# A change to a kernel

A Trainium2 kernel in raw Bass. Each change is traced through the code before it is run; then its result is given, and at the end why.

## The inputs

The reference program's inputs, by name, type and shape:

~~~text
x: float32 [128, 64, 128]
ctx_1024: float32 [128, 64, 128]
mask_BxSxS2_ik1: int32 [128, 64, 64]
L0_attn_Wq: float32 [128, 128]
L0_attn_Wk: float32 [128, 128]
L0_attn_Wv: float32 [128, 128]
L0_attn_Wo: float32 [128, 128]
L0_attn_norm_const: float32 [1, 16, 1, 1]
L0_xattn_Wq: float32 [128, 128]
L0_xattn_bq: float32 [128]
L0_xattn_Wk: float32 [128, 128]
L0_xattn_bk: float32 [128]
L0_xattn_Wv: float32 [128, 128]
L0_xattn_bv: float32 [128]
L0_xattn_Wo: float32 [128, 128]
L0_xattn_bo: float32 [128]
L0_ffn_w1: float32 [512, 128]
L0_ffn_conv_w: float32 [512, 1, 3]
L0_ffn_conv_b: float32 [512]
L0_ffn_w2: float32 [128, 512]
L1_attn_W_qkv: float32 [128, 384]
L1_attn_b_qkv: float32 [384]
L1_attn_A_qkv: float32 [128, 8]
L1_attn_B_qkv: float32 [8, 384]
L1_attn_W_proj: float32 [128, 128]
L1_attn_b_proj: float32 [128]
L1_attn_A_proj: float32 [128, 8]
L1_attn_B_proj: float32 [8, 128]
L1_xattn_Wq: float32 [16, 128, 8]
L1_xattn_Wk: float32 [16, 128, 8]
L1_xattn_Wv: float32 [16, 128, 8]
L1_xattn_Wu: float32 [128, 128]
L1_xattn_bu: float32 [128]
L1_ffn_router_w: float32 [128, 8]
L1_ffn_router_b: float32 [8]
L1_ffn_w1: float32 [8, 128, 1024]
L1_ffn_w2: float32 [8, 512, 128]
~~~

## The kernel

This version passes the check below. Parts that the changes do not touch are left out, as marked.

~~~python
from contextlib import ExitStack
from dataclasses import dataclass
import numpy as np
import concourse.bass as bass
from concourse import mybir
F32 = mybir.dt.float32
BF16 = mybir.dt.bfloat16
I32 = mybir.dt.int32
ALU = mybir.AluOpType
ACT = mybir.ActivationFunctionType
AX = mybir.AxisListType
P = 128
D = 128
S = 64
# ... lines 15 to 22 stand in the diff
F = 512
FC = F // P
X_FIRST = 8
CONV_BANK = 3
BSTEP = 32
BROWS = 2 * BSTEP + 1
E = 8
# ... lines 30 to 33 left out
C_ID, C_BLK, C_TRI, C_ONES, C_QM, C_KM, C_VM, C_IOTA = 0, 128, 256, 384, 512, 514, 522, 524
# ... lines 35 to 43 left out
GROUP = 8
XRING = 8
WRING = 4
TOTALS = 13
NO_TOKEN = 2.0 ** 20
def constants():
    c = np.zeros((P, C_N), np.float32)
    p = np.arange(P)
    c[:, C_ID:C_ID + P] = np.eye(P)
    c[:, C_BLK:C_BLK + P] = (p[:, None] // HD) == (p[None, :] // HD)
# ... lines 54 to 60 stand in the diff
    return c
class Core:
    def __init__(self, nc, nt):
        self.nc, self.nt, self.held = nc, nt, []
    def sem(self, name):
        self.held.append(self.nc.alloc_semaphore(name=name))
        return self.held[-1]
# ... lines 68 to 72 left out
def wait(eng, sem, value):
    if isinstance(value, int) and value <= 0:
        return
    eng.wait_ge(sem, value)
def pipeline(eng, nt, lead, body, unroll=1):
# ... lines 78 to 85 left out
def pipeline_pairs(eng, nt, lead, body, unroll=4):
# ... lines 87 to 94 left out
def pipeline_ring(eng, nt, lead, body, ring=RING):
# ... lines 96 to 103 left out
def pipeline_groups(eng, nt, lead, first, trail, body, group=GROUP):
# ... lines 105 to 114 left out
class Raw:
    def __init__(self, nc, ctx):
        def sb(name, shape, dt=F32):
            return ctx.enter_context(nc.sbuf_tensor(name, shape, dt))
# ... lines 119 to 173 left out
def prepare_linear(nc, k, a):
    with ExitStack() as ctx:
        def sb(name, shape, dt=F32):
            return ctx.enter_context(nc.sbuf_tensor(name, shape, dt))
# ... lines 178 to 218 left out
def prepare(nc, k, a):
    with ExitStack() as ctx:
        def sb(name, shape, dt=F32):
            return ctx.enter_context(nc.sbuf_tensor(name, shape, dt))
# ... lines 223 to 236 left out
        with nc.Block() as block:
# ... lines 238 to 251 left out
            def _(pe):
                pe.wait_ge(raw.loaded, raw.count)
                ident = k.const[:, C_ID:C_ID + P]
# ... lines 255 to 261 left out
                nc.tensor.matmul(pst[:, 6, 0:2], k.const[:, C_ONES:C_ONES + P], asum[:, :], start=True, stop=True).then_inc(s["total"], 1)
# ... lines 263 to 282 left out
            def _(dve):
                step = [0]
                order = k.sem("prep_dve_order")
# ... lines 286 to 337 left out
def layernorm_scale(nc, dve, k, n, ln, out, r=None, ready=None):
# ... lines 339 to 348 left out
def linear_attention(nc, k, a):
    with ExitStack() as ctx:
        def sb(name, shape, dt=F32):
            return ctx.enter_context(nc.sbuf_tensor("lin_" + name, shape, dt))
        def ps(name, w=512):
            return ctx.enter_context(nc.psum_tensor("lin_ps_" + name, [P, w], F32))
        ln = layernorm_memory(nc, k, ctx, "lin")
        xn = [sb(f"xn{i}", [P, D]) for i in range(2)]
# ... lines 357 to 363 left out
        at = sb("at", [P, P])
        ps_qkv = [ps("qkv0"), ps("qkv1")]
        ps_xt, ps_kv, ps_qt, ps_at, ps_y = (ps(n) for n in ("xt", "kv", "qt", "at", "y"))
# ... lines 367 to 369 left out
        nt = k.nt
        ident = k.const[:, C_ID:C_ID + P]
        def live(n):
            return not isinstance(n, int) or 0 <= n < nt
        with nc.Block() as block:
# ... lines 375 to 378 left out
            def _(dve):
# ... lines 380 to 387 left out
                def body(t, q):
# ... lines 389 to 412 left out
                    if live(t):
                        dve.wait_ge(s["y_done"], t + 1)
                        xs = k.x[:, col(t), :].rearrange("p a d -> p (a d)")
                        nc.vector.tensor_tensor(xs, xs, ps_y[:, 0:D], ALU.add).then_inc(s["x_done"], 1)
# ... lines 417 to 470 left out
            def _(pe):
                def body(t, q):
# ... lines 473 to 476 left out
                    if live(t + 2):
# ... lines 478 to 483 left out
                        nc.tensor.transpose(ps_qt[:, 0:P], qk[q][:, 0:D], ident).then_inc(s["kv_done"], 1)
                    if live(t + 4):
                        pe.wait_ge(s["xt_sb"], t + 5)
                        wait(pe, s["v_sb"], 2 * t + 6)
                        nc.tensor.matmul(ps_qkv[q][:, 0:3 * D], xt[q][:, :], k.w_lin[:, :], start=True, stop=True).then_inc(s["qkv_done"], 1)
                    if live(t):
                        pe.wait_ge(s["at_sb"], t + 1)
                        wait(pe, s["x_done"], t)
                        nc.tensor.matmul(ps_y[:, 0:D], at[:, :], k.w_lin_o[:, :], start=True, stop=True).then_inc(s["y_done"], 1)
# ... lines 493 to 516 left out
def softmax_attention(nc, k, tag, segs, after, between):
    with ExitStack() as ctx:
        def sb(name, shape, dt=F32):
            return ctx.enter_context(nc.sbuf_tensor(f"{tag}_{name}", shape, dt))
        def ps(name, w=512):
            return ctx.enter_context(nc.psum_tensor(f"{tag}_ps_{name}", [P, w], F32))
        ln = layernorm_memory(nc, k, ctx, tag)
        nt = k.nt
        last_seg = segs[-1]
        off = nt * (len(segs) - 1)
        total = nt * len(segs)
        cross, masked, route = last_seg.ctx_in is not None, last_seg.mask_in is not None, last_seg.route
        ctx_in, mask_in = last_seg.ctx_in, last_seg.mask_in
        xn = sb("xn", [P, D])
# ... lines 531 to 541 stand in the diff
        pt = sb("pt", [P, 1024])
        mx = sb("mx", [P, 16])
        ri = sb("ri", [P, NPAIR, 2])
        on = sb("on", [P, NPAIR, 2, HD])
        ot = sb("ot", [P, P])
        if masked:
            mi = sb("mi", [P, 2, S], I32)
            mb = sb("mb", [P, 2, S], BF16)
            twice = sb("twice", [P, 2, S], BF16)
        if route:
            xn2 = sb("route_xn", [P, D])
# ... lines 553 to 556 left out
            lg, lgb, eq, df, ex, cand, iota8, r1 = (sb("route_" + n, [P, GROUP, E]) for n in (
                "lg", "lgb", "eq", "df", "ex", "cand", "iota", "r1"))
            hotb = sb("route_hot", [P, GROUP, E], BF16)
            hs = sb("route_hot_sum", [P, E], BF16)
            trib = sb("route_tri", [P, 2, P], BF16)
            mx8, idx8, sm8, gate8, posf = (sb("route_" + n, [P, GROUP]) for n in ("mx", "idx", "sm", "gate", "posf"))
            rk = sb("route_rank", [P, GROUP * E + E])
            base, base0, cnt, ends, onee = (sb("route_" + n, [P, E]) for n in ("base", "base0", "cnt", "ends", "one"))
# ... lines 565 to 573 stand in the diff
                 "rstats", "rmv", "rve", "rpow", "rprod", "rshift", "rtail", "rxn", "rt_done", "l_done", "lg_sb", "order",
                 "ex_out", "ranks", "rk_sb", "scattered", "totals"] * route + ["ctx_in"] * cross + ["mask_in", "mb"] * masked
# ... lines 576 to 582 stand in the diff
            return t // nt if seg is None else seg
        def at(t, seg):
            return segs[number(t, seg)]
        def tile_of(t, seg):
            return t - nt * (min(max(t // nt, 0), len(segs) - 1) if seg is None else seg)
        def routed(t, seg):
            return route and (0 <= t - off < nt if seg is None else seg == len(segs) - 1)
        def grouped(t, seg):
            return route and (t - off >= GROUP + 2 if seg is None else seg == len(segs) - 1)
        def run(eng, body, middle, trail=GROUP - 1):
# ... lines 593 to 609 left out
            with eng.Fori(0, turns) as turn:
                for u in range(RING):
                    middle(turn * RING + (1 + u), (1 + u) % RING)
            for t in range(1 + RING * turns, nt - 6):
                middle(t, t % RING)
            for i in range(6):
                middle(nt - 6 + i, (nt - 6 + i) % RING)
                some(nt - 6 + i, nt - 5 + i, (nt, total))
            some(nt, nt + 3, (nt, total))
# ... lines 619 to 625 stand in the diff
                    if not isinstance(t, int) or 0 <= t + 5 < nt:
                        if not isinstance(t, int) or t + 5 > 0:
                            wait(sp, s["t_done"], t + before + 5)
                        elif before:
                            sp.wait_ge(s["t_done"], first)
                        sp.dma_start(cn[:, :], ctx_in[col(t + 5), :, :].rearrange("a p d -> p (a d)")).then_inc(s["ctx_in"], 16)
                    if masked and (not isinstance(t, int) or 0 <= t + 4 < nt):
                        wait(sp, s["mb"], t + 4)
# ... lines 634 to 640 left out
            def _(dve):
# ... lines 642 to 656 left out
                if masked:
                    for h2 in range(2):
                        rows = slice(S * h2, S * h2 + S)
                        nc.vector.tensor_copy(twice[rows, :, :], k.const[rows, C_ID + S * h2:C_ID + S * h2 + S].unsqueeze(1)
                                              .broadcast_to([S, 2, S]))
                if route:
# ... lines 663 to 667 left out
                    nc.vector.tensor_scalar(base0[:, :], k.const[:, C_IOTA:C_IOTA + E], float(REGION), None, ALU.mult)
                    nc.vector.tensor_scalar(base[:, :], k.const[:, C_IOTA:C_IOTA + E], float(REGION), None,
                                            ALU.mult).then_inc(s["consts"], 1)
                    dve.wait_ge(s["consts"], 3)
                mid.constants()
                def over(ap):
                    return ap.unsqueeze(2).broadcast_to([P, GROUP, E])
                def body(t, r, g, seg, span):
                    def live(x):
# ... lines 677 to 693 stand in the diff
                        o = ps_o[:, 0:NPAIR * 2 * VW].rearrange("p (g b c) -> p g b c", g=NPAIR, b=2)
                        nc.vector.reciprocal(ri[:, :, :], o[:, :, :, VW - 1]).then_inc(s["ri_done"], 1)
                    if live(t + 6):
                        if isinstance(t, int) and t in (nt - 6, nt + 1) and span[0] == nt:
                            dve.wait_ge(mid.s["x_done"], min(t, nt))
                        if isinstance(t, int) and t in (off - 6, off + 1):
                            dve.wait_ge(s["x_done"], t)
# ... lines 701 to 705 left out
                    if routed(t - 1, seg):
                        dve.wait_ge(s["rstats"], n)
                        wait(dve, s["rxn"], n - 2)
                    if live(t):
                        dve.wait_ge(s["ri_done"], t + 1)
                        wait(dve, s["ot_done"], t)
                        for h2 in range(2):
                            for b in range(2):
                                rows = slice(S * h2, S * h2 + S)
# ... lines 715 to 720 left out
                    if routed(t - 1, seg):
                        nc.vector.bn_aggr(mv2[(r + 1) % 2][:, :], rst[:, :]).then_inc(s["rmv"], 1)
                    if live(t + 3):
                        largest(0)
                        largest(1)
                        subtract(0)
                        subtract(1)
                    if live(t):
# ... lines 729 to 740 stand in the diff
                    if grouped(t, seg):
                        def after(n):
                            dve.wait_ge(s["order"], 16 * (g - 1) + n)
                        if r == 3:
                            dve.wait_ge(s["lg_sb"], g)
                            nc.vector.tensor_tensor(lgb[:, :, :], lg[:, :, :], k.router_b[:, :].unsqueeze(1).broadcast_to([P, GROUP, E]),
                                                    ALU.add).then_inc(s["order"], 1)
                            after(1)
                            nc.vector.tensor_reduce(mx8[:, :], lgb[:, :, :], axis=AX.X, op=ALU.max).then_inc(s["order"], 1)
                            after(2)
                            nc.vector.tensor_tensor(eq[:, :, :], lgb[:, :, :], over(mx8[:, :]), ALU.is_equal).then_inc(s["order"], 1)
                            nc.vector.tensor_tensor(df[:, :, :], lgb[:, :, :], over(mx8[:, :]), ALU.subtract).then_inc(s["order"], 1)
                        if r == 4:
                            after(4)
                            nc.vector.scalar_tensor_tensor(
                                cand[:, :, :].rearrange("p a e -> p (a e)"), eq[:, :, :].rearrange("p a e -> p (a e)"), -float(E),
                                iota8[:, :, :].rearrange("p a e -> p (a e)"), ALU.mult, ALU.add).then_inc(s["order"], 1)
                            after(5)
                            nc.vector.tensor_reduce(idx8[:, :], cand[:, :, :], axis=AX.X, op=ALU.min).then_inc(s["order"], 1)
                            after(6)
                            nc.vector.tensor_tensor(hotb[:, :, :], cand[:, :, :], over(idx8[:, :]), ALU.is_equal).then_inc(s["order"], 1)
                            after(7)
                            with nc.allow_low_precision("counts up to 8 are exact"):
                                nc.vector.tensor_reduce(hs[:, :], hotb[:, :, :].rearrange("p t e -> p e t"), axis=AX.X,
                                                        op=ALU.add).then_inc(s["order"], 1)
                        if r == 5:
                            dve.wait_ge(s["ex_out"], g)
                            nc.vector.tensor_reduce(sm8[:, :], ex[:, :, :], axis=AX.X, op=ALU.add).then_inc(s["order"], 1)
                            after(9)
                            nc.vector.reciprocal(gate8[:, :], sm8[:, :]).then_inc(s["order"], 1)
                        if r == 6:
                            dve.wait_ge(s["rk_sb"], g)
                            nc.vector.tensor_tensor(r1[:, :, :], rk[:, 0:GROUP * E].rearrange("p (t e) -> p t e", e=E),
                                                    base[:, :].unsqueeze(1).broadcast_to([P, GROUP, E]), ALU.add).then_inc(s["order"], 1)
                            after(11)
                            nc.vector.tensor_tensor(r1[:, :, :], r1[:, :, :], hotb[:, :, :], ALU.mult).then_inc(s["order"], 1)
                            nc.vector.tensor_tensor(base[:, :], base[:, :], rk[:, GROUP * E:], ALU.add).then_inc(s["order"], 1)
                            after(13)
                            nc.vector.tensor_reduce(posf[:, :], r1[:, :, :], axis=AX.X, op=ALU.add).then_inc(s["order"], 1)
                            after(14)
                            nc.vector.tensor_copy(k.xr[:, col(8 * (g - 1), GROUP), GATE], gate8[:, :]).then_inc(s["order"], 1)
                            nc.vector.tensor_copy(k.place[:, col(8 * (g - 1), GROUP)], posf[:, :]).then_inc(s["order"], 1)
                run(dve, body, mid.engines["dve"](dve))
                dve.wait_ge(s["x_done"], total)
# ... lines 785 to 808 left out
            def _(pool):
                pool.wait_ge(s["consts"], 3 if route else 2)
                pool.wait_ge(mid.s["consts"], 1)
                if route:
                    pool.wait_ge(k.zeroed, 16)
                def body(t, r, g, seg, span):
                    def live(x):
                        return not isinstance(x, int) or span[0] <= x < span[1]
                    n = t - off
                    if routed(t - 15, seg):
                        m = n - 15
                        pool.wait_ge(s["order"], 16 * (m // GROUP) + 16)
# ... lines 821 to 824 left out
                    if live(t + 6):
                        layernorm_rstd(nc, pool, t + 6, ln)
                        pool.wait_ge(ln["rstd"], t + 7)
                        nc.gpsimd.tensor_tensor(minus[:, 1:2], ln["mv"][:, 0:1], ln["r"][:, :], ALU.mult).then_inc(s["product"], 1)
                        pool.wait_ge(s["product"], t + 7)
                        nc.gpsimd.tensor_tensor(shift[:, :], minus[:, 0:1], minus[:, 1:2], ALU.mult).then_inc(s["shift"], 1)
                    if routed(t - 1, seg):
                        mv, sh = mv2[(r + 1) % 2], shift2[(r + 1) % 2]
                        pool.wait_ge(s["rmv"], n)
                        nc.gpsimd.tensor_tensor(ve2[:, :], mv[:, 1:2], ln["eps"][:, :], ALU.add).then_inc(s["rve"], 1)
                        pool.wait_ge(s["rve"], n)
                        nc.gpsimd.tensor_tensor(mv[:, 1:2], ve2[:, :], ln["half"][:, :], ALU.pow).then_inc(s["rpow"], 1)
                        pool.wait_ge(s["rpow"], n)
                        nc.gpsimd.tensor_tensor(pr2[:, :], mv[:, 0:1], mv[:, 1:2], ALU.mult).then_inc(s["rprod"], 1)
                        nc.gpsimd.tensor_copy(k.xr[:, n - 1, MEAN:RSTD + 1], mv[:, :]).then_inc(s["rtail"], 1)
                        pool.wait_ge(s["rprod"], n)
# ... lines 841 to 851 stand in the diff
                        xs = k.x[:, col(tile_of(t + 4, seg)), :].rearrange("p a d -> p (a d)")
                        nc.gpsimd.tensor_tensor(xs, xs, at(t + 4, seg).bo, ALU.add).then_inc(s["biased"], 1)
                run(pool, body, mid.engines["pool"](pool), 2 * GROUP - 1)
                if route:
                    pool.wait_ge(s["scattered"], 16 * nt)
            @block.scalar
            def _(act):
                act.wait_ge(s["consts"], 3 if route else 2)
                act.wait_ge(mid.s["consts"], 1)
                def body(t, r, g, seg, span):
                    def live(x):
                        return not isinstance(x, int) or span[0] <= x < span[1]
                    n = t - off
                    def exponentials(hf):
# ... lines 866 to 881 stand in the diff
                        k_in = ps_j[:, P:2 * P].rearrange("p (b q) -> p b q", b=2)
                        bias_k = at(t + 4, seg).bias_k
                        if bias_k is None:
# ... lines 885 to 891 stand in the diff
                                                 scale=qmask[:, h2:h2 + 1]).then_inc(s["q_sb"], 1)
                        for b in range(2):
                            rows = slice(S * b, S * b + S)
                            wait(act, s["av_done"], t + 1)
# ... lines 896 to 923 stand in the diff
                    if live(t + 6):
                        act.wait_ge(s["shift"], t + 7)
                        wait(act, s["t_done"], t + 6)
                        nc.scalar.activation(xn[:, :], k.x[:, col(tile_of(t + 6, seg)), :].rearrange("p a d -> p (a d)"), ACT.Identity,
                                             bias=shift[:, 0:1], scale=ln["r"][:, 0:1]).then_inc(ln["normed"], 1)
                    if routed(t - 1, seg):
                        q = (r + 1) % 2
                        nc.scalar.activation(xn2[:, :], k.x[:, col(n - 1), :].rearrange("p a d -> p (a d)"), ACT.Identity,
                                             bias=shift2[q][:, 0:1], scale=mv2[q][:, 1:2]).then_inc(s["rxn"], 1)
                run(act, body, mid.engines["act"](act))
            @block.tensor
            def _(pe):
                pe.wait_ge(s["consts"], 3 if route else 2)
                pe.wait_ge(mid.s["consts"], 1)
                if route:
                    pe.wait_ge(k.expert_weights, 48)
                def body(t, r, g, seg, span):
                    def live(x):
                        return not isinstance(x, int) or span[0] <= x < span[1]
# ... lines 943 to 952 stand in the diff
                            pe.wait_ge(mid.s["xt_sb"], nt)
                        if t == nt - 4:
                            pe.wait_ge(mid.s["g"], nt - 1)
                        if t == nt - 3:
# ... lines 957 to 963 stand in the diff
                        pe.wait_ge(s["q_sb"], 2 * t + 8)
                        wait(pe, s["sub_done"], 2 * t + 6)
# ... lines 966 to 1005 stand in the diff
                        wait(pe, s["v_sb"], 2 * t + 8)
                        nc.tensor.matmul(ps_j[:, P:2 * P], w[:, 1, :], xct[:, kv:kv + P], start=True, stop=True)
# ... lines 1008 to 1054 stand in the diff
    ln = layernorm_memory(nc, k, ctx, "ffn")
    nt = k.nt
    xr, xq, xd = (sb(n, [P, D]) for n in ("xr", "xq", "xd"))
    xn = [sb(f"xn{i}", [P, D]) for i in range(2)]
    shift = sb("ln_shift", [P, 1])
    minus = sb("ln_minus", [P, 2])
    xdt = [sb(f"xdt{i}", [P, 3, 2, S]) for i in range(RING)]
# ... lines 1062 to 1070 left out
    ps_xt, ps_h, ps_y = banks[0], banks[1:3], banks[4]
# ... lines 1072 to 1075 left out
    ident = k.const[:, C_ID:C_ID + P]
    def live(n):
        return not isinstance(n, int) or 0 <= n < nt
# ... lines 1079 to 1086 left out
    def on_dve(dve):
        def body(t, r):
            if isinstance(t, int) and t == -7:
                dve.wait_ge(left["x_done"], nt - 6)
            if isinstance(t, int) and t == 0:
                dve.wait_ge(left["x_done"], nt)
# ... lines 1093 to 1109 left out
            if live(t):
                dve.wait_ge(s["y_done"], t + 1)
                dve.wait_ge(s["r2"], t + 1)
                xs = k.x[:, col(t), :].rearrange("p a d -> p (a d)")
                nc.vector.scalar_tensor_tensor(xs, ps_y[:, 0:D], r2[:, col(t)], xs, ALU.mult, ALU.add).then_inc(s["x_done"], 1)
# ... lines 1115 to 1134 left out
    def on_pool(pool):
        def body(t, r):
            if live(t + 7):
                layernorm_rstd(nc, pool, t + 7, ln)
                pool.wait_ge(ln["rstd"], t + 8)
                nc.gpsimd.tensor_tensor(minus[:, 1:2], ln["mv"][:, 0:1], ln["r"][:, :], ALU.mult).then_inc(s["product"], 1)
                pool.wait_ge(s["product"], t + 8)
                nc.gpsimd.tensor_tensor(shift[:, :], minus[:, 0:1], minus[:, 1:2], ALU.mult).then_inc(s["shift"], 1)
            if live(t + 2):
                pool.wait_ge(s["step1"], t + 3)
                nc.gpsimd.tensor_tensor(r2[:, col(t + 2)], step[1][:, :], k.wscale[:, 1:2], ALU.mult).then_inc(s["r2"], 1)
        return body
    def on_act(act):
        def body(t, r):
            if live(t + 1):
                act.wait_ge(s["gqt_done"], t + 2)
                wait(act, s["y_done"], t + 1)
                nc.scalar.activation(gqt[:, :], ps_gq, ACT.Copy).then_inc(s["gqt_sb"], 1)
# ... lines 1153 to 1157 left out
            if live(t + 7):
                act.wait_ge(s["shift"], t + 8)
                wait(act, s["xr"], t + 6)
                nc.scalar.activation(xn[(r + 1) % 2][:, :], k.x[:, col(t + 7), :].rearrange("p a d -> p (a d)"), ACT.Identity,
                                     bias=shift[:, 0:1], scale=ln["r"][:, 0:1]).then_inc(ln["normed"], 1)
# ... lines 1163 to 1166 left out
            if live(t + 6):
                act.wait_ge(s["xq"], t + 7)
                wait(act, s["xt_done"], t + 6)
                nc.scalar.activation(xd[:, :], xq[:, :], ACT.Copy, scale=step[0][:, 0:1]).then_inc(s["xd"], 1)
            if live(t + 5):
                act.wait_ge(s["xt_done"], t + 6)
                wait(act, s["h_done"], t + 2)
                tokens = ps_xt[:, 0:P].rearrange("p (b q) -> p b q", b=2)
                nc.scalar.activation(xdt[(r + 1) % RING][:, 1, :, :], tokens, ACT.Copy)
                nc.scalar.activation(xdt[(r + 1) % RING][:, 0, :, 1:S], tokens[:, :, 0:S - 1], ACT.Copy)
                nc.scalar.activation(xdt[(r + 1) % RING][:, 2, :, 0:S - 1], tokens[:, :, 1:S], ACT.Copy).then_inc(s["xt_sb"], 1)
        return body
    def on_pe(pe):
        def body(t, r):
            if isinstance(t, int) and t == -5:
                pe.wait_ge(left["xct_sb"], nt)
            if isinstance(t, int) and t == -3:
                pe.wait_ge(left["k_sb"], nt)
                pe.wait_ge(left["q_sb"], 2 * nt)
                pe.wait_ge(left["v_sb"], 2 * nt)
            if isinstance(t, int) and t == -2:
                pe.wait_ge(left["sub_done"], 2 * nt)
            if isinstance(t, int) and t == -1:
                pe.wait_ge(left["pt_sb"], 2 * nt)
            if isinstance(t, int) and t == 0:
                pe.wait_ge(left["x_done"], nt)
            if live(t):
                pe.wait_ge(s["gqt_sb"], t + 1)
                wait(pe, s["x_done"], t)
                for c in range(FC):
                    last = nc.tensor.matmul(ps_y[:, 0:D], gqt[:, c * P:(c + 1) * P], k.w2t[:, c, :],
                                            start=c == 0, stop=c == FC - 1)
                last.then_inc(s["y_done"], 1)
# ... lines 1200 to 1214 left out
            if live(t + 5):
                pe.wait_ge(s["xd"], t + 6)
                wait(pe, s["xt_sb"], t + 5)
                nc.tensor.transpose(ps_xt[:, 0:P], xd[:, :], ident).then_inc(s["xt_done"], 1)
        return body
    return Between(constants, {"dve": on_dve, "pool": on_pool, "act": on_act, "pe": on_pe}, s)
def experts(nc, k, ctx, block, scattered, totals, banks, out, w1):
    nt = k.nt
    ne = nt + E - 1
    def sb(name, shape, dt=F32):
        return ctx.enter_context(nc.sbuf_tensor("exp_" + name, shape, dt))
    xg = [sb(f"xg{i}", [P, R]) for i in range(XRING)]
    w1b = [sb(f"w1b{i}", [P, 2 * F]) for i in range(WRING)]
    xn = sb("xn", [P, D])
# ... lines 1229 to 1234 left out
    ps_g, ps_u, ps_y, ps_t = banks[0:2], banks[2:4], banks[4:6], banks[6]
# ... lines 1236 to 1240 left out
    def live(n):
        return not isinstance(n, int) or 0 <= n < ne
    @block.sync
    def _(sp):
        sp.wait_ge(totals, TOTALS)
        def weights(t, r, free=0):
            e = sp.value_load(k.owner[0:1, col(t)], min_val=0, max_val=E - 1)
            wait(sp, s["up_done"], free)
            sp.dma_start(w1b[r % WRING][:, :], w1[bass.ds(e, 1), :, :].rearrange("one d f -> d (one f)")
                         ).then_inc(s[f"w_in{r % WRING}"], 16)
# ... lines 1251 to 1326 left out
                nc.tensor.transpose(ps_t[:, 0:P], xn[:, :], k.const[:, C_ID:C_ID + P]).then_inc(s["t_done"], 1)
# ... lines 1328 to 1350 left out
def decoder(nc, a, out):
    nt = a["x"].shape[0] // 2
    with ExitStack() as ctx:
        def sb(name, shape, dt=F32):
            return ctx.enter_context(nc.sbuf_tensor(name, shape, dt))
# ... lines 1356 to 1358 left out
        k.const = sb("const_sb", [P, C_N])
# ... lines 1360 to 1373 left out
        k.router_w = sb("router_w", [P, E])
# ... lines 1375 to 1422 left out
~~~

## The check

Each version is built for the chip and then run in the instruction-level simulator with its race detector on. The run must end, and the outputs must be finite and agree with the reference within bounds. A version can fail by a data race, a semaphore race, a deadlock, NaN or inf, wrong values, a read of memory that it has not written, or a refusal by the build. The simulator fills memory that was never written with NaN and refuses most reads of bytes that still belong to an earlier tile.

## Change 1, to the kernel above

~~~diff
--- before.py
+++ after.py
@@ -15,8 +15,8 @@
 H = 16
 HD = D // H
 NPAIR = H // 2
-NPH = NPAIR // 2
-HALF = P // 2
+QUARTER = P // 4
+NPQ = NPAIR // 4
 RING = 4
 VW = 2 * HD + 1
 VPAD = 96 - 2 * VW
@@ -54,7 +54,7 @@
     c[:, C_TRI:C_TRI + P] = p[:, None] < p[None, :]
     c[:, C_ONES:C_ONES + P] = 1.0
     c[:, C_QM:C_QM + 2] = (p[:, None] // HD % 2 == np.arange(2)[None, :]) * (1.0 / np.sqrt(np.float32(HD)))
-    c[:, C_KM:C_KM + NPH] = p[:, None] // (2 * HD) % NPH == np.arange(NPH)[None, :]
+    c[:, C_KM:C_KM + NPQ] = p[:, None] // (2 * HD) % NPQ == np.arange(NPQ)[None, :]
     c[:, C_VM:C_VM + 2] = (p[:, None] // S) == np.arange(2)[None, :]
     c[:, C_IOTA:C_IOTA + N_IOTA] = np.arange(N_IOTA)[None, :]
     c[:, C_TOKEN:C_TOKEN + N_TILES] = np.arange(N_TILES)[None, :] * P + p[:, None]
@@ -531,11 +531,11 @@
         shift = sb("ln_shift", [P, 1])
         minus = sb("ln_minus", [P, 2])
         cn = sb("cn", [P, D]) if cross else None
-        xct = sb("xct", [P, 3 * P])
+        xcts = [sb(f"xct{i}", [P, 3 * P]) for i in range(2)]
         qm = sb("qm", [P, 2, 2, S])
         qb = sb("qb", [P, len(segs), 2])
         kt = sb("kt", [P, 2, S])
-        km = sb("km", [P, 2, NPH, S])
+        km = sb("km", [P, 2, NPQ, S])
         vb = [sb(f"vb{i}", [P, NPAIR * 2 * VW + VPAD]) for i in range(RING)]
         vbv = [v[:, 0:NPAIR * 2 * VW].rearrange("p (g b c) -> p g b c", g=NPAIR, b=2) for v in vb]
         pr = [sb(f"pr{i}", [P, 1024]) for i in range(2)]
@@ -565,9 +565,14 @@
             ne = k.nt + E - 1
             ge = sb("route_ge", [1, ne, E])
             own = sb("route_own", [1, 2, ne])
-        ps_s = ctx.enter_context(nc.psum_tensor(f"{tag}_ps_s", [P, 2, 512], F32))
-        ps_pt = [ps("pt0"), ps("pt1")]
-        ps_m, ps_j, ps_o, ps_y = ps("m"), ps("j"), ps("o"), ps("y")
+        ps_s = ctx.enter_context(nc.psum_tensor(f"{tag}_ps_s", [P, 4, 512], F32))
+        ps_pt, ps_m, ps_j, ps_o = ps("pt"), ps("m"), ps("j"), ps("o")
+        ps_y = ps_m[:, 3 * P:4 * P]
+        o_w = NPAIR * 2 * VW
+        ps_ot = ps_o[:, o_w:o_w + P]
+        ps_l = ps_o[:, o_w + P:o_w + P + GROUP * E]
+        rank_w = GROUP * E
+        ps_r = ps_j[:, 3 * P:3 * P + rank_w + E]
         names = ["consts", "product", "shift", "t_done", "xct_sb", "ot_done", "ot_sb", "proj_done", "q_sb", "k_sb", "km_done", "v_sb",
                  "s_done", "max_done", "sub_done", "exp_done", "pt_done", "pt_sb", "av_done", "ri_done", "on_done", "y_done",
                  "biased", "x_done"] + [
@@ -576,7 +581,7 @@
         s = {n: k.sem(f"{tag}_{n}") for n in names}
         ident = k.const[:, C_ID:C_ID + P]
         qmask = k.const[:, C_QM:C_QM + 2]
-        kmask = k.const[:, C_KM:C_KM + NPH]
+        kmask = k.const[:, C_KM:C_KM + NPQ]
         vmask = k.const[:, C_VM:C_VM + 2]
         av_w = 2 * VW + VPAD
         def number(t, seg):
@@ -619,7 +624,7 @@
             loop(nt + 3, 2 * nt - 6, 1)
             some(2 * nt - 6, total + trail, (nt, total))
         with nc.Block() as block:
-            mid = between(nc, k, ctx, block, [ps_m[:, :], ps_j[:, :], ps_s[:, 0, :], ps_pt[1][:, :], ps_y[:, :]], s)
+            mid = between(nc, k, ctx, block, [ps_m[:, :], ps_j[:, :], ps_s[:, 0, :], ps_pt[:, :], ps_o[:, :]], s)
             @block.sync
             def _(sp):
                 def body(t, before, first, masked):
@@ -677,17 +682,17 @@
                         return not isinstance(x, int) or span[0] <= x < span[1]
                     n = t - off
                     def scores_of(hf):
-                        return ps_s[:, hf, :].rearrange("p (c x) -> p c x", x=S)
+                        return ps_s[:, 2 * hf:2 * hf + 2, 0:256].rearrange("p j (c x) -> p j c x", x=S)
                     def largest(hf):
-                        dve.wait_ge(s["s_done"], 2 * t + 7 + hf)
-                        nc.vector.tensor_reduce(mx[:, 8 * hf:8 * hf + 8], scores_of(hf), axis=AX.X,
+                        dve.wait_ge(s["s_done"], 4 * t + 14 + 2 * hf)
+                        nc.vector.tensor_reduce(mx[:, 8 * hf:8 * hf + 8].rearrange("p (j c) -> p j c", j=2), scores_of(hf), axis=AX.X,
                                                 op=ALU.max).then_inc(s["max_done"], 1)
                     def subtract(hf):
                         dve.wait_ge(s["max_done"], 2 * t + 7 + hf)
                         wait(dve, s["pt_done"], 2 * t + 3 + hf)
                         nc.vector.tensor_tensor(
-                            pr[(r + 3) % 2][:, 512 * hf:512 * hf + 512].rearrange("p (c x) -> p c x", x=S), scores_of(hf),
-                            mx[:, 8 * hf:8 * hf + 8].unsqueeze(2).broadcast_to([P, 8, S]),
+                            pr[(r + 3) % 2][:, 512 * hf:512 * hf + 512].rearrange("p (j c x) -> p j c x", j=2, x=S), scores_of(hf),
+                            mx[:, 8 * hf:8 * hf + 8].rearrange("p (j c) -> p j c", j=2).unsqueeze(3).broadcast_to([P, 2, 4, S]),
                             ALU.subtract).then_inc(s["sub_done"], 1)
                     if live(t):
                         dve.wait_ge(s["av_done"], t + 1)
@@ -729,12 +734,12 @@
                         dve.wait_ge(s["biased"], t + 1)
                         dve.wait_ge(s["y_done"], t + 1)
                         xs = k.x[:, col(tile_of(t, seg)), :].rearrange("p a d -> p (a d)")
-                        nc.vector.tensor_tensor(xs, xs, ps_y[:, 0:D], ALU.add).then_inc(s["x_done"], 1)
+                        nc.vector.tensor_tensor(xs, xs, ps_y, ALU.add).then_inc(s["x_done"], 1)
                     if routed(t, seg):
                         dve.wait_ge(s["x_done"], t + 1)
                     if masked and live(t + 4) and at(t + 4, seg).mask_in is not None:
                         dve.wait_ge(s["mask_in"], 32 * (n + 5))
-                        wait(dve, s["s_done"], 2 * t + 8)
+                        wait(dve, s["s_done"], 4 * t + 16)
                         nc.vector.tensor_scalar(mb[:, :, :], mi[:, :, :], 0.0, MASKED, ALU.is_equal, ALU.mult).then_inc(s["mb"], 1)
                     if routed(t, seg):
                         nc.vector.bn_stats(rst[:, :], k.x[:, col(n), :].rearrange("p a d -> p (a d)")).then_inc(s["rstats"], 1)
@@ -841,11 +846,11 @@
                         nc.gpsimd.tensor_tensor(sh[:, :], minus[:, 0:1], pr2[:, :], ALU.mult).then_inc(s["rshift"], 1)
                     if live(t + 4):
                         pool.wait_ge(s["k_sb"], t + 5)
-                        wait(pool, s["s_done"], 2 * t + 8)
+                        wait(pool, s["s_done"], 4 * t + 16)
                         for b in range(2):
                             last = nc.gpsimd.tensor_tensor(
-                                km[:, b, :, :], kt[:, b, :].unsqueeze(1).broadcast_to([P, NPH, S]),
-                                kmask.unsqueeze(2).broadcast_to([P, NPH, S]), ALU.mult)
+                                km[:, b, :, :], kt[:, b, :].unsqueeze(1).broadcast_to([P, NPQ, S]),
+                                kmask.unsqueeze(2).broadcast_to([P, NPQ, S]), ALU.mult)
                         last.then_inc(s["km_done"], 1)
                     if live(t + 4):
                         pool.wait_ge(ln["normed"], t + 5)
@@ -866,16 +871,28 @@
                         act.wait_ge(s["sub_done"], 2 * t + 7 + hf)
                         c = pr[(r + 3) % 2][:, 512 * hf:512 * hf + 512]
                         nc.scalar.activation(c, c, ACT.Exp).then_inc(s["exp_done"], 1)
+                    def weights(hf):
+                        act.wait_ge(s["pt_done"], 2 * t + 3 + hf)
+                        wait(act, s["av_done"], t + 1)
+                        nc.scalar.activation(pt[:, 512 * hf:512 * hf + 512], ps_pt[:, :], ACT.Copy).then_inc(s["pt_sb"], 1)
                     if live(t + 1):
-                        for hf in range(2):
-                            act.wait_ge(s["pt_done"], 2 * t + 3 + hf)
-                            wait(act, s["av_done"], t + 1)
-                            nc.scalar.activation(pt[:, 512 * hf:512 * hf + 512], ps_pt[hf][:, :],
-                                                 ACT.Copy).then_inc(s["pt_sb"], 1)
+                        weights(0)
+                    lo = 0 if live(t + 5) else 2 * P
+                    hi = 3 * P if routed(t - 2, seg) else 2 * P if live(t + 5) and at(t + 5, seg).ctx_in is not None else P
+                    if live(t + 5):
+                        act.wait_ge(s["t_done"], t + 6)
+                    if routed(t - 2, seg):
+                        act.wait_ge(s["rt_done"], n - 1)
+                    if hi > lo:
+                        nc.scalar.activation(xcts[(r + 1) % 2][:, lo:hi], ps_m[:, lo:hi], ACT.Copy).then_inc(s["xct_sb"], 1)
                     if live(t):
                         act.wait_ge(s["ot_done"], t + 1)
                         wait(act, s["y_done"], t)
-                        nc.scalar.activation(ot[:, :], ps_y[:, P:2 * P], ACT.Copy).then_inc(s["ot_sb"], 1)
+                        nc.scalar.activation(ot[:, :], ps_ot, ACT.Copy).then_inc(s["ot_sb"], 1)
+                    if grouped(t, seg) and r == 3:
+                        act.wait_ge(s["l_done"], 8 * g)
+                        wait(act, s["order"], 16 * (g - 2) + 1)
+                        nc.scalar.activation(lg[:, :, :].rearrange("p t e -> p (t e)"), ps_l, ACT.Copy).then_inc(s["lg_sb"], 1)
                     if live(t + 4):
                         act.wait_ge(s["proj_done"], t + 5)
                         wait(act, s["km_done"], t + 4)
@@ -885,7 +902,10 @@
                             nc.scalar.activation(kt[:, :, :], k_in, ACT.Copy).then_inc(s["k_sb"], 1)
                         else:
                             nc.scalar.activation(kt[:, :, :], k_in, ACT.Identity, bias=bias_k).then_inc(s["k_sb"], 1)
-                        wait(act, s["s_done"], 2 * t + 8)
+                    if live(t + 1):
+                        weights(1)
+                    if live(t + 4):
+                        wait(act, s["s_done"], 4 * t + 16)
                         q_in = ps_j[:, 0:P].rearrange("p (b q) -> p b q", b=2)
                         for h2 in range(2):
                             nc.scalar.activation(qm[:, :, h2, :], q_in, ACT.Identity, bias=qb[:, number(t + 4, seg), h2:h2 + 1],
@@ -896,28 +916,15 @@
                             nc.scalar.activation(vbv[r % RING][rows, :, b, 0:2 * HD],
                                                  ps_j[rows, 2 * P:3 * P].rearrange("p (g c) -> p g c", g=NPAIR),
                                                  ACT.Copy).then_inc(s["v_sb"], 1)
-                    if grouped(t, seg) and r == 2:
-                        act.wait_ge(s["l_done"], 8 * g)
-                        wait(act, s["order"], 16 * (g - 2) + 1)
-                        nc.scalar.activation(lg[:, :, :].rearrange("p t e -> p (t e)"), ps_j[:, 3 * P:3 * P + GROUP * E],
-                                             ACT.Copy).then_inc(s["lg_sb"], 1)
+                    if grouped(t, seg) and r == 5:
+                        act.wait_ge(s["ranks"], g)
+                        nc.scalar.activation(rk[:, :], ps_r, ACT.Copy).then_inc(s["rk_sb"], 1)
                     if live(t + 3):
                         exponentials(0)
                         exponentials(1)
                     if grouped(t, seg) and r == 4:
                         act.wait_ge(s["order"], 16 * (g - 1) + 4)
                         nc.scalar.activation(ex[:, :, :], df[:, :, :], ACT.Exp).then_inc(s["ex_out"], 1)
-                    lo = 0 if live(t + 5) else 2 * P
-                    hi = 3 * P if routed(t - 2, seg) else 2 * P if live(t + 5) and at(t + 5, seg).ctx_in is not None else P
-                    if live(t + 5):
-                        act.wait_ge(s["t_done"], t + 6)
-                    if routed(t - 2, seg):
-                        act.wait_ge(s["rt_done"], n - 1)
-                    if hi > lo:
-                        nc.scalar.activation(xct[:, lo:hi], ps_m[:, lo:hi], ACT.Copy).then_inc(s["xct_sb"], 1)
-                    if grouped(t, seg) and r == 5:
-                        act.wait_ge(s["ranks"], g)
-                        nc.scalar.activation(rk[:, :], ps_m[:, 3 * P:3 * P + GROUP * E + E], ACT.Copy).then_inc(s["rk_sb"], 1)
                     if routed(t - 1, seg):
                         act.wait_ge(s["rshift"], n)
                         wait(act, s["rt_done"], n - 1)
@@ -943,10 +950,10 @@
                     n = t - off
                     def weights_t(hf):
                         pe.wait_ge(s["exp_done"], 2 * t + 3 + hf)
-                        wait(pe, s["pt_sb"], 2 * t + 1 + hf)
+                        wait(pe, s["pt_sb"], 2 * t + 2 + hf)
                         for i in range(4):
                             c = 512 * hf + P * i
-                            last = nc.tensor.transpose(ps_pt[hf][:, P * i:P * i + P], pr[(r + 1) % 2][:, c:c + P], ident)
+                            last = nc.tensor.transpose(ps_pt[:, P * i:P * i + P], pr[(r + 1) % 2][:, c:c + P], ident)
                         last.then_inc(s["pt_done"], 1)
                     if isinstance(t, int) and span[0] == nt:
                         if t == nt - 5:
@@ -957,7 +964,6 @@
                             pe.wait_ge(mid.s["g"], nt)
                         if t == nt - 1:
                             pe.wait_ge(mid.s["gqt_sb"], nt)
-                        if t == nt:
                             pe.wait_ge(mid.s["x_done"], nt)
                     if live(t + 3):
                         pe.wait_ge(s["km_done"], t + 4)
@@ -966,40 +972,57 @@
                         mask = at(t + 3, seg).mask_in is not None
                         if mask:
                             pe.wait_ge(s["mb"], n + 4)
-                            for hf in range(2):
-                                rows = slice(HALF * hf, HALF * hf + HALF)
-                                nc.tensor.matmul(ps_s[:, hf, :].rearrange("p (g c) -> p g c", g=4),
+                            for j in (0, 2, 1, 3):
+                                rows = slice(S * (j // 2), S * (j // 2) + S)
+                                nc.tensor.matmul(ps_s[:, j, 0:256].rearrange("p (g c) -> p g c", g=NPQ),
                                                  twice[rows, :, :].rearrange("p h c -> p (h c)"),
-                                                 mb[rows, :, :].rearrange("p b c -> p (b c)").unsqueeze(1).broadcast_to([S, 4, P]),
+                                                 mb[rows, :, :].rearrange("p b c -> p (b c)").unsqueeze(1).broadcast_to([S, NPQ, P]),
                                                  start=True, stop=False)
                         for b in range(2):
-                            for hf in range(2):
-                                rows = slice(HALF * hf, HALF * hf + HALF)
+                            for j in range(4):
+                                rows = slice(QUARTER * j, QUARTER * j + QUARTER)
                                 last = nc.tensor.matmul(
-                                    ps_s[:, hf, :].rearrange("p (g b c) -> p g b c", g=4, b=2)[:, :, b, :],
+                                    ps_s[:, j, 0:256].rearrange("p (g b c) -> p g b c", g=NPQ, b=2)[:, :, b, :],
                                     qm[rows, b, :, :].rearrange("p h c -> p (h c)"), km[rows, b, :, :],
                                     start=not mask, stop=not mask or b == 1)
                                 if b == 1:
                                     last.then_inc(s["s_done"], 1)
                     if live(t + 1):
                         weights_t(0)
-                        weights_t(1)
+                    if live(t + 5):
+                        pe.wait_ge(ln["normed"], t + 6)
+                        wait(pe, s["xct_sb"], t + 5)
+                        wait(pe, s["x_done"], t)
+                        last = nc.tensor.transpose(ps_m[:, 0:P], xn[:, :], ident)
+                        if at(t + 5, seg).ctx_in is not None:
+                            pe.wait_ge(s["ctx_in"], 16 * (t + 6 - (nt if isinstance(t, int) and t + 5 >= off else 0)))
+                            last = nc.tensor.transpose(ps_m[:, P:2 * P], cn[:, :], ident)
+                        last.then_inc(s["t_done"], 1)
+                    if routed(t - 2, seg):
+                        pe.wait_ge(s["rxn"], n - 1)
+                        wait(pe, s["xct_sb"], t + 5)
+                        wait(pe, s["x_done"], min(t, total))
+                        nc.tensor.transpose(ps_m[:, 2 * P:3 * P], xn2[:, :], ident).then_inc(s["rt_done"], 1)
                     if live(t):
                         pe.wait_ge(s["on_done"], t + 1)
-                        wait(pe, s["x_done"], t)
-                        nc.tensor.transpose(ps_y[:, P:2 * P], on[:, :, :, :].rearrange("p g h d -> p (g h d)"),
+                        nc.tensor.transpose(ps_ot, on[:, :, :, :].rearrange("p g h d -> p (g h d)"),
                                             ident).then_inc(s["ot_done"], 1)
-                    if routed(t - 3, seg):
-                        pe.wait_ge(s["xct_sb"], t + 5)
-                        wait(pe, s["v_sb"], 2 * min(t + 4, total) if isinstance(t, int) else 2 * t + 8)
-                        if r == 3:
-                            wait(pe, s["lg_sb"], g - 1 if isinstance(t, int) and n < 2 * GROUP else g)
-                        slot = 3 * P + E * ((r + 5) % GROUP)
-                        nc.tensor.matmul(ps_j[:, slot:slot + E], xct[:, 2 * P:3 * P], k.router_w[:, :], start=True,
-                                         stop=True).then_inc(s["l_done"], 1)
+                    if grouped(t, seg) and r == 5:
+                        pe.wait_ge(s["order"], 16 * (g - 1) + 8)
+                        wait(pe, s["v_sb"], 2 * min(t + 4, total))
+                        nc.tensor.matmul(ps_r[:, 0:rank_w], trib[:, 0, :], hotb[:, :, :].rearrange("p t e -> p (t e)"),
+                                         start=True, stop=False)
+                        for d in range(1, GROUP):
+                            nc.tensor.matmul(ps_r[:, d * E:rank_w], trib[:, 1, :],
+                                             hotb[:, 0:GROUP - d, :].rearrange("p t e -> p (t e)"), start=False, stop=d == GROUP - 1)
+                        nc.tensor.matmul(ps_r[:, rank_w:rank_w + E], trib[:, 1, :], hs[:, :], start=True,
+                                         stop=True).then_inc(s["ranks"], 1)
+                    if r == 6 and grouped(t, seg):
+                        wait(pe, s["rk_sb"], g)
                     if live(t + 4):
                         w = at(t + 4, seg).w
                         kv = P if at(t + 4, seg).ctx_in is not None else 0
+                        xct = xcts[r % 2]
                         pe.wait_ge(s["xct_sb"], t + 5)
                         wait(pe, s["k_sb"], t + 4)
                         wait(pe, s["q_sb"], 2 * t + 8)
@@ -1008,47 +1031,34 @@
                         nc.tensor.matmul(ps_j[:, 0:P], w[:, 0, :], xct[:, 0:P], start=True, stop=True)
                         nc.tensor.matmul(ps_j[:, 2 * P:3 * P], xct[:, kv:kv + P], w[:, 2, :], start=True,
                                          stop=True).then_inc(s["proj_done"], 1)
-                    if grouped(t, seg) and r == 5:
-                        pe.wait_ge(s["order"], 16 * (g - 1) + 8)
-                        wait(pe, s["xct_sb"], min(t + 5, total + 7) if isinstance(t, int) else t + 5)
-                        width = GROUP * E
-                        nc.tensor.matmul(ps_m[:, 3 * P:3 * P + width], trib[:, 0, :], hotb[:, :, :].rearrange("p t e -> p (t e)"),
-                                         start=True, stop=False)
-                        for d in range(1, GROUP):
-                            nc.tensor.matmul(ps_m[:, 3 * P + d * E:3 * P + width], trib[:, 1, :],
-                                             hotb[:, 0:GROUP - d, :].rearrange("p t e -> p (t e)"), start=False, stop=d == GROUP - 1)
-                        nc.tensor.matmul(ps_m[:, 3 * P + width:3 * P + width + E], trib[:, 1, :], hs[:, :], start=True,
-                                         stop=True).then_inc(s["ranks"], 1)
-                    if r == 6 and grouped(t, seg):
-                        wait(pe, s["rk_sb"], g)
-                    if live(t + 5):
-                        pe.wait_ge(ln["normed"], t + 6)
-                        wait(pe, s["xct_sb"], t + 5)
-                        last = nc.tensor.transpose(ps_m[:, 0:P], xn[:, :], ident)
-                        if at(t + 5, seg).ctx_in is not None:
-                            pe.wait_ge(s["ctx_in"], 16 * (t + 6 - (nt if isinstance(t, int) and t + 5 >= off else 0)))
-                            last = nc.tensor.transpose(ps_m[:, P:2 * P], cn[:, :], ident)
-                        last.then_inc(s["t_done"], 1)
-                    if routed(t - 2, seg):
-                        pe.wait_ge(s["rxn"], n - 1)
-                        wait(pe, s["xct_sb"], t + 5)
-                        nc.tensor.transpose(ps_m[:, 2 * P:3 * P], xn2[:, :], ident).then_inc(s["rt_done"], 1)
+                    if live(t + 1):
+                        weights_t(1)
                     if live(t):
                         pe.wait_ge(s["ot_sb"], t + 1)
-                        wait(pe, s["x_done"], t)
-                        nc.tensor.matmul(ps_y[:, 0:D], ot[:, :], at(t, seg).w[:, 3, :], start=True, stop=True).then_inc(s["y_done"], 1)
+                        if live(t + 5) or routed(t - 2, seg):
+                            pe.wait_ge(s["xct_sb"], t + 6)
+                        nc.tensor.matmul(ps_y, ot[:, :], at(t, seg).w[:, 3, :], start=True, stop=True).then_inc(s["y_done"], 1)
+                    if routed(t - 3, seg):
+                        pe.wait_ge(s["xct_sb"], t + 5)
+                        if r == 3 and grouped(t, seg):
+                            wait(pe, s["lg_sb"], g)
+                        slot = E * ((r + 5) % GROUP)
+                        nc.tensor.matmul(ps_l[:, slot:slot + E], xcts[r % 2][:, 2 * P:3 * P], k.router_w[:, :], start=True,
+                                         stop=True).then_inc(s["l_done"], 1)
                     if live(t + 1):
-                        pe.wait_ge(s["pt_sb"], 2 * t + 4)
                         pe.wait_ge(s["v_sb"], 2 * t + 4)
                         wait(pe, s["on_done"], t + 1)
-                        for g in range(NPAIR):
-                            last = nc.tensor.matmul(ps_o[:, 2 * VW * g:2 * VW * g + av_w], pt[:, P * g:P * g + P],
-                                                    vb[(r + 1) % RING][:, 2 * VW * g:2 * VW * g + av_w], start=True, stop=True)
+                        for i in range(NPAIR):
+                            if i % 4 == 0:
+                                pe.wait_ge(s["pt_sb"], 2 * t + 3 + i // 4)
+                            width = av_w if i + 1 < NPAIR else 2 * VW
+                            last = nc.tensor.matmul(ps_o[:, 2 * VW * i:2 * VW * i + width], pt[:, P * i:P * i + P],
+                                                    vb[(r + 1) % RING][:, 2 * VW * i:2 * VW * i + width], start=True, stop=True)
                         last.then_inc(s["av_done"], 1)
                 run(pe, body, mid.engines["pe"](pe))
             if after is not None:
                 after(nc, k, ctx, block, s["scattered"], s["totals"],
-                      [ps_s[:, 0, :], ps_s[:, 1, :], ps_pt[0][:, :], ps_pt[1][:, :], ps_o[:, :], ps_y[:, :], ps_j[:, :]])
+                      [ps_s[:, 0, :], ps_s[:, 1, :], ps_s[:, 2, :], ps_s[:, 3, :], ps_pt[:, :], ps_o[:, :], ps_j[:, :]])
 def bit_ffn(nc, k, ctx, block, banks, left):
     def sb(name, shape, dt=F32):
         return ctx.enter_context(nc.sbuf_tensor("ffn_" + name, shape, dt))
~~~

### Trace

1. Hunks in order.
 - Constants: `NPH`/`HALF` become `NPQ = 2`, `QUARTER = 32`, and the `C_KM` mask narrows to 2 columns.
 - SBUF: `xct` becomes `xcts[2]`, `km` becomes [P,2,2,64].
 - PSUM: `ps_s` takes 4 banks, and `ps_pt`, `ps_m`, `ps_j`, `ps_o` one each. `ps_y` moves into `ps_m` 384:512, `ps_ot` and `ps_l` into `ps_o`, `ps_r` into `ps_j`.
 - `between` gets banks m, j, s0, pt, o.
 - DVE: scores are read over two banks, and `s_done` counts four per tile.
 - Pool: the `km` width and `s_done` values change.
 - ACT: `weights(0)` and `weights(1)` are split, the `xct` copy moves earlier, `lg` moves to r == 3, and `rk` reads `ps_j`.
 - PE: one `ps_pt`, four row tiles, transposes moved earlier, ranks before projections, router logits after y, and narrower last AV.
 - `after` receives seven renamed banks.

2. Space. PSUM is 4 + 4 = 8 banks of 2 KiB, exactly what the Trainium skill's PSUM page gives. SBUF gains one [P,384] fp32 buffer (1.5 KiB) and loses 2·2·64·4 = 1 KiB from `km`, so growth is small. `o_w` = 8·2·17 = 272, so `ps_ot` is 272:400 and `ps_l` is 400:464. `ps_r` is 384:456. All fit in 512 columns.

3. Do the quarters keep the head order? HD = 8, so a pair is 16 rows and a quarter is two pairs. Quarter j, group g is pair 2j+g; `p // 16 % 2` selects g. In `pr` it lands at 512·(j//2) + 256·(j%2) + 128g + 64b, which is 128·pair + 64b. The order holds. Each quarter has its own bank, so the four score row tiles never target one bank together. Masked banks start with a mask matmul whose 64 rows contain the quarter's rows, and the following scores use `start=False`. The unmasked case starts each disjoint b block and accumulates nothing. This closes.

4. Counts of `s_done`. At t = 0, scores of tile 3 take it from 12 to 16. `largest(0)` waits 14 (banks 0, 1) and `largest(1)` waits 16. `km`, `qm` and `mb` for tile 4 wait `4 * t + 16` = 16, all scores of tile 3. Bank writes for the next tile wait `sub_done` 2t+6, both halves of tile t+2. The counts agree. The reduce output [P,2,4] matches its input without X, and the broadcast [P,2,4,64] matches the subtract.

5. Single `ps_pt`. `weights_t(0)` for tile t+1 waits `pt_sb` 2t+2, both copies of the former tile. `weights_t(1)` waits 2t+3, the first copy of this one. Does this form a cycle? ACT's `weights(0)` precedes everything else in its body, and `weights(1)` follows the k copy, which needs projections PE issues before `weights_t(1)`. PE then needs `ot_sb`, already copied. AV waits 2t+3 and then 2t+4. No cycle appears in the steady body.

6. `ps_o`. AV piece i = 6 writes 204:300 and runs into `ps_ot` at 272. Before it, y waited `ot_sb` t+1, so ACT has read `ps_ot`, and the next transpose overwrites those columns. Piece 7 stops at 272, leaving `ps_l` alone. At r == 3 the logits write waits `lg_sb` g, after ACT's read. In `ps_j`, ranks wait all v copies, and the next projections at r == 6 wait `rk_sb` g. These close.

7. `xcts`. At t = 0 ACT writes tile 5 to slot 1 while PE projects tile 4 from slot 0. The next write of slot 0 comes after `t_done` 7, which PE issues behind tile 4's projections and any logits of the same trip. Parities agree.

8. `ps_m` now holds transposes read by ACT and y read by DVE. The Trainium skill's PSUM page says TensorE writing and VectorE reading one bank and quadrant at once collide even at disjoint columns. In the body, transposes gained `wait(pe, s["x_done"], t)`, and y waits `xct_sb` t+6 when a copy is live. With segment transposes ended, y of tile t still waits `ot_sb`, reached through `on_done` t+1, which DVE issues after the add of tile t-1. Inside one segment the bank is ordered.

9. Does `bit_ffn` keep that order? Its `ps_xt = banks[0]` is `ps_m`. Its PE entry guards are unchanged: at t == -5, `pe.wait_ge(left["xct_sb"], nt)`; `left["x_done"]` nt is not awaited until t == 0. The run's entry lines are left out, but the guards show the overlap: DVE at -7 needs only `left["x_done"]` nt-6, PE at -1 needs `pt_sb` 2nt, and only 0 needs `x_done` nt. So middle trip -5 falls beside left trip nt-5.

10. Trace it with nt = 16. Left t = 11: PE writes y of tile 11 to `ps_m[:, 384:512]`, and DVE's add reads it and raises `x_done` to 12. Left trip 11 has no live transpose (tile 16), and its AV waits only `v_sb`, `pt_sb` and `on_done` 12. DVE issues that `on_done` before the add of tile 11. Middle trip -5 on PE then waits `xct_sb` 16 (already met at left t = 10), `xd` ≥ 1 and nothing for `xt_sb`, and issues `nc.tensor.transpose(ps_xt[:, 0:P], xd[:, :], ident)`.

11. Could `xd` order it? `xd` tile 0 is ACT's work at middle trip -6, from an `xq` DVE must give by trip -6. That lies before DVE's add of left tile 11. Shifting the interleave by one trip gives the same shape with tile 10: the middle's -6 work still precedes the add. So a PE write to bank m and a DVE read of bank m have no wait between them. It recurs for middle trips -4 to -2 against later left tiles. In the old layout y had its own bank, which the middle first wrote at trip 0 behind `x_done` nt.

12. The other handed banks. `ps_o` as the middle's y is first written at 0 after `left["x_done"]` nt, which implies its reads ended. `ps_pt` is guarded by `pt_sb` 2nt. On exit, the moved `pe.wait_ge(mid.s["x_done"], nt)` at t == nt-1 covers AV of tile nt into `ps_o`. `ps_m` is covered by `mid.s["xt_sb"]` nt. Only the entry into `ps_m` is open.

13. A second doubt: `min(t, total)` and `2 * min(t + 4, total)` are now unguarded by `isinstance(t, int)`, while the removed lines had such a guard. Whether a loop value may be compared there rests on the left-out `loop` and on the builder, so this cannot decide the verdict, though a refusal or a wait for `total` is possible.

14. Weighing: the steady body closes, including the riskiest reuse inside it. The fault supported by printed lines is the middle FFN's transpose into `ps_m` beside the left segment's DVE read of `ps_y`, unordered at entry. The forecast is a PSUM bank conflict reported as a data race, with the bare `min` as the lesser alternative.

Verdict before the run: it fails with a data race (chance of passing: 23 in 100).

### Result

The version failed with a data race.

~~~text
PsumBankConflict: PSUM bank conflict (core 0): PE WRITE(sx_ps_m) and the earlier DVE READ(sx_ps_m) both use PSUM bank 5, partitions 0-31, and nothing orders them: the earlier instruction is DVE instruction #1286 and engine PE is only synchronized with DVE instructions through #1281.
Prior Instruction I-2101 : DVE TensorTensor wait:S[sx_y_done]>=61 out=[dt.float32@x_sb_set+7920:[[8448, 128], [1, 128]]] in=[dt.float32@x_sb_set+7920:[[8448, 128], [1, 128]], dt.float32@sx_ps_m_set+384:[[512, 128], [1, 128]]] op=AluOpType.add  update:S[sx_x_done]++1
Current Instruction I-13633 :  PE Matmult wait:S[ffn_xd]>=1 out=[dt.float32@sx_ps_m_set:[[512, 128], [1, 128]]] in=[dt.float32@const_sb_set:[[668, 128], [1, 128]], dt.float32@ffn_xd_set:[[128, 128], [1, 128]]] start_tensor_calc=True stop_tensor_calc=True is_transpose=True tile_size=(128, 128) tile_position=(0, 0)  update:S[ffn_xt_done]++1
~~~

## Trying a fix

Steps 9 to 11 found this: PE instruction I-13633, first FFN transpose behind `ffn_xd` 1, overwrites bank 5 beside DVE I-2101, tile 60's add. PE knows DVE through #1281, not #1286. Each early FFN transpose needs `x_done` for the latest y: nt-3 at -5, rising to nt at -2.

~~~diff
--- before.py
+++ after.py
@@ -1189,4 +1189,6 @@
     def on_pe(pe):
         def body(t, r):
+            if isinstance(t, int) and -5 <= t < -1:
+                pe.wait_ge(left["x_done"], nt + 2 + t)
             if isinstance(t, int) and t == -5:
                 pe.wait_ge(left["xct_sb"], nt)
~~~

The x row stride 8448 and offset 7920 fit 64 tiles of 132, so tile 60 is nt-4, likely the left trip just before middle trip -5. The four waits then cover each preceding add before the next transpose. In the other direction, y waits `ot_sb`, behind ACT's FFN copy. The risk is a deadlock if the left-out interleave is uneven, or a later fault; a pass is still the likelier outcome. Chance of passing: 75 in 100.

The patched version passed the check.

The run confirms that the four waits end the race without a deadlock, which bears out the forecast's reading of the left-out interleave; it tested none of the waits at -4, -3 and -2 alone, and the patched version was not run on a chip. The patch cures the fault and keeps the bank layout. It gives up the overlap of these FFN transposes with the left adds. No other printed entry needs the same mend.

## Why change 1 failed

The deciding rule is the Trainium skill's PSUM page: a TensorE write and a VectorE read of one bank and quadrant collide even at disjoint columns. The message applies the same rule. Before the change y lay in the bank `ps_y`, which it shared only with the transpose of `on` at `ps_y[:, P:2 * P]` (so it was not quite y's own, as step 11 has it), and which the FFN first wrote at trip 0, behind `left["x_done"]` nt; the guard on `left["xct_sb"]` was enough for a bank that only ACT read. By that page a chip is harmed when the accesses overlap: status 1004 and wrong read data (not run).

The trace in hindsight. Steps 8 to 11 decided it, and the message names their kind of pair, but with the add of the next tile. With nt = 64 that add belongs to tile nt-4. Its y was written by PE before the FFN transpose, so step 9's "middle trip -5 falls beside left trip nt-5" is false by one trip: the transpose follows left trip nt-4. Step 10's pair, tile 11 of 16, is therefore tile nt-5, whose add is ordered: PE's left trip nt-4 waits `on_done` nt-3, which DVE issues after that add. Step 11's shift to tile 10 goes the wrong way; the open tile there is 12. Its claim that the middle's -6 work precedes the add of tile 11 or 10 rests on step 9's interleave; the race needs only that this work does not follow the add of tile 12. Recurrence at trips -4 to -2 was not run separately. Step 13's doubt about the bare `min` is settled: the version built, and the patched version keeps those lines and passes. The patched version also keeps step 12's other banks and their entry and exit guards, and no report came from them.

To carry over. When a PSUM tile moves into a bank that is also handed to an overlapping stage, check each write that stage makes to the bank during the overlap, not only the first, against every other engine that may still access the same bank and quadrant, at any column, since the old entry guard was written for the bank's former users.
